# Gated feed-forward: new PSUM bank assignment for the up projection, its issue split around the down projection, and a later output evacuation

A Trainium2 kernel in raw Bass, reviewed for correctness before it was run.

## The reference

~~~python
import numpy as np
import jax
import jax.numpy as jnp
def _softmax(x, axis=-1):
    return jax.nn.softmax(x, axis=axis)
def _gelu(x):
    return jax.nn.gelu(x, approximate=True)
def _silu(x):
    return jax.nn.silu(x)
def _sigmoid(x):
    return jax.nn.sigmoid(x)
def _layernorm(x, axis=-1, eps=1e-05):
    m = jnp.mean(x, axis=axis, keepdims=True)
    v = jnp.var(x, axis=axis, keepdims=True)
    return (x - m) / jnp.sqrt(v + eps)
def _scatter_add(tgt, idx, src, axis=0):
    return tgt.at[idx].add(src)
def _segment_sum(src, seg, n):
    return jax.ops.segment_sum(src, seg, n)
kernel_name = 'mk_xattn_ffn_d2_seqx_r8_51dac0'
def setup_inputs(seed: int=0):
    np.random.seed(seed)
    _w = jnp.asarray
    def _rec_inputs():
        import jax
        import jax.numpy as jnp
        _rk = jax.random.key(seed)
        x = 7.22e-05 + 1 * jax.random.normal(jax.random.fold_in(_rk, 1), (128, 64, 128), jnp.float32)
        _lenS = 64 - jax.random.randint(jax.random.fold_in(_rk, 7), (128,), 0, max(1, 64 // 4) + 1, jnp.int32)
        _lenS2 = 64 - jax.random.randint(jax.random.fold_in(_rk, 8), (128,), 0, max(1, 64 // 4) + 1, jnp.int32)
        _ctx_1024P = jax.random.normal(jax.random.fold_in(_rk, 11), (128, 16, 128), jnp.float32)
        _ctx_1024c = jax.random.dirichlet(jax.random.fold_in(_rk, 511), 0.3 * jnp.ones((16,), jnp.float32), (128, 64))
        _ctx_1024t = jnp.einsum('bsk,bkd->bsd', _ctx_1024c, _ctx_1024P)
        _ctx_1024t = _ctx_1024t * jax.lax.rsqrt(jnp.mean(jnp.square(_ctx_1024t)) + 1e-12) * 0.953939
        ctx_1024 = 4.13588e-05 + 0.999923 * (_ctx_1024t + 0.3 * jax.random.normal(jax.random.fold_in(_rk, 611), (128, 64, 128), jnp.float32))
        return (x, ctx_1024)
    x, ctx_1024 = _rec_inputs()
    def _L0_xattn_setup():
        import jax, jax.numpy as jnp
        import numpy as np
        D_MODEL = 128
        N_HEADS = 16
        HEAD_DIM = D_MODEL // N_HEADS
        EPS = 1e-05
        def layer_norm(x, g, b):
            mu = jnp.mean(x, axis=-1, keepdims=True)
            var = jnp.mean(jnp.square(x - mu), axis=-1, keepdims=True)
            return (x - mu) * jax.lax.rsqrt(var + EPS) * g + b
        key = jax.random.key(seed)
        ks = jax.random.split(key, 16)
        B, S, D = (4, 256, D_MODEL)
        s = 1.0 / np.sqrt(D)
        inp = {'query': jax.random.normal(ks[0], (B, S, D), jnp.float32), 'key': jax.random.normal(ks[1], (B, S, D), jnp.float32), 'value': jax.random.normal(ks[2], (B, S, D), jnp.float32), 'Wq': jax.random.normal(ks[3], (D, D), jnp.float32) * s, 'bq': jnp.zeros((D,), jnp.float32), 'Wk': jax.random.normal(ks[4], (D, D), jnp.float32) * s, 'bk': jnp.zeros((D,), jnp.float32), 'Wv': jax.random.normal(ks[5], (D, D), jnp.float32) * s, 'bv': jnp.zeros((D,), jnp.float32), 'Wo': jax.random.normal(ks[6], (D, D), jnp.float32) * s, 'bo': jnp.zeros((D,), jnp.float32), 'Wg': jax.random.normal(ks[7], (D, 1), jnp.float32) * s, 'ln_q_g': jnp.ones((D,), jnp.float32), 'ln_q_b': jnp.zeros((D,), jnp.float32), 'ln_kv_g': jnp.ones((D,), jnp.float32), 'ln_kv_b': jnp.zeros((D,), jnp.float32), 'ln_o_g': jnp.ones((D,), jnp.float32), 'ln_o_b': jnp.zeros((D,), jnp.float32)}
        return inp
    _L0_xattn_all = _L0_xattn_setup()
    _L0_xattn_in = {k: v for k, v in _L0_xattn_all.items() if k in ('Wq', 'bq', 'Wk', 'bk', 'Wv', 'bv', 'Wo', 'bo', 'Wg', 'ln_q_g', 'ln_q_b', 'ln_kv_g', 'ln_kv_b', 'ln_o_g', 'ln_o_b')}
    del _L0_xattn_all
    def _L0_ffn_setup():
        import jax, jax.numpy as jnp
        import numpy as np
        D_IN, D_HID = (128, 512)
        def _ternary(key, shape):
            return jax.random.randint(key, shape, -1, 2).astype(jnp.float32)
        def _tlin(x, w, s):
            return jnp.einsum('bsi,oi->bso', x, w) * s
        key = jax.random.key(seed)
        ks = jax.random.split(key, 12)
        inv = lambda fan: 1.0 / np.sqrt(fan).astype(np.float32)
        return {'x': jax.random.normal(ks[0], (4, 256, D_IN), dtype=jnp.float32), 'w1_w': _ternary(ks[1], (D_HID, D_IN)), 'w1_s': jax.random.uniform(ks[2], (D_HID,), dtype=jnp.float32) * inv(D_IN), 'w2_w': _ternary(ks[3], (D_HID, D_IN)), 'w2_s': jax.random.uniform(ks[4], (D_HID,), dtype=jnp.float32) * inv(D_IN), 'h1_w': _ternary(ks[5], (D_HID, D_HID)), 'h1_s': jax.random.uniform(ks[6], (D_HID,), dtype=jnp.float32) * inv(D_HID), 'h2_w': _ternary(ks[7], (D_HID, D_HID)), 'h2_s': jax.random.uniform(ks[8], (D_HID,), dtype=jnp.float32) * inv(D_HID), 'w3_w': _ternary(ks[9], (D_IN, D_HID)), 'w3_s': jax.random.uniform(ks[10], (D_IN,), dtype=jnp.float32) * inv(D_HID)}
    _L0_ffn_all = _L0_ffn_setup()
    _L0_ffn_in = {k: v for k, v in _L0_ffn_all.items() if k in ('w1_w', 'w1_s', 'w2_w', 'w2_s', 'h1_w', 'h1_s', 'h2_w', 'h2_s', 'w3_w', 'w3_s')}
    del _L0_ffn_all
    def _L1_xattn_setup():
        import jax, jax.numpy as jnp
        import numpy as np
        D_MODEL = 128
        N_HEAD = 16
        def _split_heads(x):
            B, S, D = x.shape
            return x.reshape(B, S, N_HEAD, D // N_HEAD).transpose(0, 2, 1, 3)
        key = jax.random.key(seed)
        ks = jax.random.split(key, 11)
        B, S, D = (2, 256, D_MODEL)
        s = 1.0 / np.sqrt(D)
        inp = {'q': jax.random.normal(ks[0], (B, S, D), jnp.float32), 'k': jax.random.normal(ks[1], (B, S, D), jnp.float32), 'v': jax.random.normal(ks[2], (B, S, D), jnp.float32), 'w_q': jax.random.normal(ks[3], (D, D), jnp.float32) * s, 'b_q': jnp.zeros((D,), jnp.float32), 'w_k': jax.random.normal(ks[4], (D, D), jnp.float32) * s, 'b_k': jnp.zeros((D,), jnp.float32), 'w_v': jax.random.normal(ks[5], (D, D), jnp.float32) * s, 'b_v': jnp.zeros((D,), jnp.float32), 'w_o': jax.random.normal(ks[6], (D, D), jnp.float32) * s, 'b_o': jnp.zeros((D,), jnp.float32)}
        return inp
    _L1_xattn_all = _L1_xattn_setup()
    _L1_xattn_in = {k: v for k, v in _L1_xattn_all.items() if k in ('w_q', 'b_q', 'w_k', 'b_k', 'w_v', 'b_v', 'w_o', 'b_o')}
    del _L1_xattn_all
    def _L1_ffn_setup():
        import jax, jax.numpy as jnp
        import numpy as np
        HIDDEN = 128
        INTER = 512
        key = jax.random.key(seed)
        k1, k2, k3, k4, k5 = jax.random.split(key, 5)
        hidden_states = jax.random.normal(k1, (4, 256, HIDDEN), dtype=jnp.float32)
        W1 = jax.random.normal(k2, (HIDDEN, INTER), dtype=jnp.float32) * (1.0 / np.sqrt(HIDDEN))
        b1 = jax.random.normal(k3, (INTER,), dtype=jnp.float32) * 0.02
        W2 = jax.random.normal(k4, (INTER, HIDDEN), dtype=jnp.float32) * (1.0 / np.sqrt(INTER))
        b2 = jax.random.normal(k5, (HIDDEN,), dtype=jnp.float32) * 0.02
        return {'hidden_states': hidden_states, 'W1': W1, 'b1': b1, 'W2': W2, 'b2': b2}
    _L1_ffn_all = _L1_ffn_setup()
    _L1_ffn_in = {k: v for k, v in _L1_ffn_all.items() if k in ('W1', 'b1', 'W2', 'b2')}
    del _L1_ffn_all
    return {'x': x, 'ctx_1024': ctx_1024, 'L0_xattn_Wq': _L0_xattn_in['Wq'], 'L0_xattn_bq': _L0_xattn_in['bq'], 'L0_xattn_Wk': _L0_xattn_in['Wk'], 'L0_xattn_bk': _L0_xattn_in['bk'], 'L0_xattn_Wv': _L0_xattn_in['Wv'], 'L0_xattn_bv': _L0_xattn_in['bv'], 'L0_xattn_Wo': _L0_xattn_in['Wo'], 'L0_xattn_bo': _L0_xattn_in['bo'], 'L0_xattn_Wg': _L0_xattn_in['Wg'], 'L0_xattn_ln_q_g': _L0_xattn_in['ln_q_g'], 'L0_xattn_ln_q_b': _L0_xattn_in['ln_q_b'], 'L0_xattn_ln_kv_g': _L0_xattn_in['ln_kv_g'], 'L0_xattn_ln_kv_b': _L0_xattn_in['ln_kv_b'], 'L0_xattn_ln_o_g': _L0_xattn_in['ln_o_g'], 'L0_xattn_ln_o_b': _L0_xattn_in['ln_o_b'], 'L0_ffn_w1_w': _L0_ffn_in['w1_w'], 'L0_ffn_w1_s': _L0_ffn_in['w1_s'], 'L0_ffn_w2_w': _L0_ffn_in['w2_w'], 'L0_ffn_w2_s': _L0_ffn_in['w2_s'], 'L0_ffn_h1_w': _L0_ffn_in['h1_w'], 'L0_ffn_h1_s': _L0_ffn_in['h1_s'], 'L0_ffn_h2_w': _L0_ffn_in['h2_w'], 'L0_ffn_h2_s': _L0_ffn_in['h2_s'], 'L0_ffn_w3_w': _L0_ffn_in['w3_w'], 'L0_ffn_w3_s': _L0_ffn_in['w3_s'], 'L1_xattn_w_q': _L1_xattn_in['w_q'], 'L1_xattn_b_q': _L1_xattn_in['b_q'], 'L1_xattn_w_k': _L1_xattn_in['w_k'], 'L1_xattn_b_k': _L1_xattn_in['b_k'], 'L1_xattn_w_v': _L1_xattn_in['w_v'], 'L1_xattn_b_v': _L1_xattn_in['b_v'], 'L1_xattn_w_o': _L1_xattn_in['w_o'], 'L1_xattn_b_o': _L1_xattn_in['b_o'], 'L1_ffn_W1': _L1_ffn_in['W1'], 'L1_ffn_b1': _L1_ffn_in['b1'], 'L1_ffn_W2': _L1_ffn_in['W2'], 'L1_ffn_b2': _L1_ffn_in['b2']}
def reference(x, ctx_1024, L0_xattn_Wq, L0_xattn_bq, L0_xattn_Wk, L0_xattn_bk, L0_xattn_Wv, L0_xattn_bv, L0_xattn_Wo, L0_xattn_bo, L0_xattn_Wg, L0_xattn_ln_q_g, L0_xattn_ln_q_b, L0_xattn_ln_kv_g, L0_xattn_ln_kv_b, L0_xattn_ln_o_g, L0_xattn_ln_o_b, L0_ffn_w1_w, L0_ffn_w1_s, L0_ffn_w2_w, L0_ffn_w2_s, L0_ffn_h1_w, L0_ffn_h1_s, L0_ffn_h2_w, L0_ffn_h2_s, L0_ffn_w3_w, L0_ffn_w3_s, L1_xattn_w_q, L1_xattn_b_q, L1_xattn_w_k, L1_xattn_b_k, L1_xattn_w_v, L1_xattn_b_v, L1_xattn_w_o, L1_xattn_b_o, L1_ffn_W1, L1_ffn_b1, L1_ffn_W2, L1_ffn_b2):
    import jax
    import jax.numpy as jnp
    def _L0_xattn_ref(query, key, value, Wq, bq, Wk, bk, Wv, bv, Wo, bo, Wg, ln_q_g, ln_q_b, ln_kv_g, ln_kv_b, ln_o_g, ln_o_b):
        import jax, jax.numpy as jnp
        import numpy as np
        D_MODEL = 128
        N_HEADS = 16
        HEAD_DIM = D_MODEL // N_HEADS
        EPS = 1e-05
        def layer_norm(x, g, b):
            mu = jnp.mean(x, axis=-1, keepdims=True)
            var = jnp.mean(jnp.square(x - mu), axis=-1, keepdims=True)
            return (x - mu) * jax.lax.rsqrt(var + EPS) * g + b
        B, S, D = query.shape
        H, Hd = (N_HEADS, HEAD_DIM)
        scale = Hd ** (-0.5)
        qn = layer_norm(query, ln_q_g, ln_q_b)
        kn = layer_norm(key, ln_kv_g, ln_kv_b)
        vn = layer_norm(value, ln_kv_g, ln_kv_b)
        q = (qn @ Wq + bq).reshape(B, S, H, Hd)
        k = (kn @ Wk + bk).reshape(B, S, H, Hd)
        v = (vn @ Wv + bv).reshape(B, S, H, Hd)
        scores = jnp.einsum('bqhd,bkhd->bhqk', q, k) * scale
        attn = jax.nn.softmax(scores, axis=-1)
        out = jnp.einsum('bhqk,bkhd->bqhd', attn, v).reshape(B, S, D)
        out = out @ Wo + bo
        gate = jax.nn.sigmoid(qn @ Wg)
        out = gate * out
        out = layer_norm(out, ln_o_g, ln_o_b)
        return out
    def _L0_ffn_ref(x, w1_w, w1_s, w2_w, w2_s, h1_w, h1_s, h2_w, h2_s, w3_w, w3_s):
        import jax, jax.numpy as jnp
        import numpy as np
        D_IN, D_HID = (128, 512)
        def _ternary(key, shape):
            return jax.random.randint(key, shape, -1, 2).astype(jnp.float32)
        def _tlin(x, w, s):
            return jnp.einsum('bsi,oi->bso', x, w) * s
        h = jax.nn.silu(_tlin(x, w1_w, w1_s)) * _tlin(x, w2_w, w2_s)
        h = jax.nn.gelu(_tlin(h, h1_w, h1_s), approximate=False)
        h = jax.nn.gelu(_tlin(h, h2_w, h2_s), approximate=False)
        return _tlin(h, w3_w, w3_s)
    def _L1_xattn_ref(q, k, v, w_q, b_q, w_k, b_k, w_v, b_v, w_o, b_o):
        import jax, jax.numpy as jnp
        import numpy as np
        D_MODEL = 128
        N_HEAD = 16
        def _split_heads(x):
            B, S, D = x.shape
            return x.reshape(B, S, N_HEAD, D // N_HEAD).transpose(0, 2, 1, 3)
        qh = _split_heads(q @ w_q.T + b_q)
        kh = _split_heads(k @ w_k.T + b_k)
        vh = _split_heads(v @ w_v.T + b_v)
        d_k = qh.shape[-1]
        scores = jnp.einsum('bhqd,bhkd->bhqk', qh, kh) / jnp.sqrt(jnp.float32(d_k))
        attn = jax.nn.softmax(scores, axis=-1)
        out = jnp.einsum('bhqk,bhkd->bhqd', attn, vh)
        B, H, S, d = out.shape
        out = out.transpose(0, 2, 1, 3).reshape(B, S, H * d)
        return out @ w_o.T + b_o
    def _L1_ffn_ref(hidden_states, W1, b1, W2, b2):
        import jax, jax.numpy as jnp
        import numpy as np
        HIDDEN = 128
        INTER = 512
        h = jax.nn.relu(jnp.einsum('bsh,hi->bsi', hidden_states, W1) + b1)
        return jnp.einsum('bsi,ih->bsh', h, W2) + b2
    x = x + _L0_xattn_ref(_layernorm(x, axis=-1), ctx_1024, ctx_1024, L0_xattn_Wq, L0_xattn_bq, L0_xattn_Wk, L0_xattn_bk, L0_xattn_Wv, L0_xattn_bv, L0_xattn_Wo, L0_xattn_bo, L0_xattn_Wg, L0_xattn_ln_q_g, L0_xattn_ln_q_b, L0_xattn_ln_kv_g, L0_xattn_ln_kv_b, L0_xattn_ln_o_g, L0_xattn_ln_o_b)
    x = x + _L0_ffn_ref(_layernorm(x, axis=-1), L0_ffn_w1_w, L0_ffn_w1_s, L0_ffn_w2_w, L0_ffn_w2_s, L0_ffn_h1_w, L0_ffn_h1_s, L0_ffn_h2_w, L0_ffn_h2_s, L0_ffn_w3_w, L0_ffn_w3_s)
    x = x + _L1_xattn_ref(_layernorm(x, axis=-1), ctx_1024, ctx_1024, L1_xattn_w_q, L1_xattn_b_q, L1_xattn_w_k, L1_xattn_b_k, L1_xattn_w_v, L1_xattn_b_v, L1_xattn_w_o, L1_xattn_b_o)
    x = x + _L1_ffn_ref(_layernorm(x, axis=-1), L1_ffn_W1, L1_ffn_b1, L1_ffn_W2, L1_ffn_b2)
    return x
_drawn_inputs = setup_inputs
def setup_inputs(seed=0):
    import zlib
    import numpy as np
    out = dict(_drawn_inputs(seed))
    spreads = {'L0_xattn_bq': (0.0, 0.1),
     'L0_xattn_bk': (0.0, 0.1),
     'L0_xattn_bv': (0.0, 0.1),
     'L0_xattn_bo': (0.0, 0.1),
     'L0_xattn_ln_q_g': (1.0, 0.2),
     'L0_xattn_ln_q_b': (0.0, 0.1),
     'L0_xattn_ln_kv_g': (1.0, 0.2),
     'L0_xattn_ln_kv_b': (0.0, 0.1),
     'L0_xattn_ln_o_g': (1.0, 0.2),
     'L0_xattn_ln_o_b': (0.0, 0.1),
     'L1_xattn_b_q': (0.0, 0.1),
     'L1_xattn_b_k': (0.0, 0.1),
     'L1_xattn_b_v': (0.0, 0.1),
     'L1_xattn_b_o': (0.0, 0.1)}
    factors = {}
    for name, (base, spread) in spreads.items():
        noise = np.random.default_rng([zlib.crc32(name.encode()), seed]).standard_normal(out[name].shape)
        drawn = base * np.exp(spread * noise) if base else spread * noise
        out[name] = jnp.asarray(drawn.astype(out[name].dtype))
    for name, factor in factors.items():
        out[name] = (out[name] * factor).astype(out[name].dtype)
    return out
~~~

## The kernel before

This version passed the check below.

Parts that the change does not touch are left out, as marked.

~~~python
from contextlib import ExitStack
import concourse.bass as bass
from concourse import mybir
ALU = mybir.AluOpType
ACT = mybir.ActivationFunctionType
AX = mybir.AxisListType
F32 = mybir.dt.float32
F32R = mybir.dt.float32r
I32 = mybir.dt.int32
P = 128
EPS = 1e-5
HEADS = 16
HEAD_DIM = 8
SEQ = 64
PER_TILE = P // SEQ
PAIRS = HEADS // 2
PAIR_COLS = 32
UNROLL = 4
def wait(eng, sem, count):
    if isinstance(count, int) and count <= 0:
        return
    eng.wait_ge(sem, count)
def span(i, width):
    return slice(i * width, (i + 1) * width) if isinstance(i, int) else bass.ds(i * width, width)
class Steps:
    def __init__(self, total, lead, lag, unroll):
# ... lines 27 to 43 left out
def prepare(nc, t, a):
    with ExitStack() as ctx:
        def sb(name, shape, dt=F32):
            return ctx.enter_context(nc.sbuf_tensor(name, shape, dt))
        def sem(name):
            return ctx.enter_context(nc.semaphore(name))
# ... lines 50 to 60 left out
        ps = ctx.enter_context(nc.psum_tensor("prep_ps", [P, 4, 512], F32))
        ps_b = ctx.enter_context(nc.psum_tensor("prep_ps_b", [P, 512], F32))
        ps_r = ctx.enter_context(nc.psum_tensor("prep_ps_r", [P, 2, 512], F32))
# ... lines 64 to 76 left out
        XQ = 4
        NT = t.tiles // XQ
        GROUPS = [("w1", 0), ("w2", 0)] + [("h1", c) for c in range(4)] + [("h2", c) for c in range(4)] + [("w3", 0)]
        with nc.Block() as block:
# ... lines 81 to 152 left out
            def _(pe):
# ... lines 154 to 159 left out
                for g in range(11):
                    which = g if g < 2 else 2 if g < 6 else 3 if g < 10 else 4
                    pe.wait_ge(ld_raw[which], 64 if which in (2, 3) else 16)
                    if g >= 4:
                        pe.wait_ge(hi_taken, g - 3)
# ... lines 165 to 226 left out
def attention(nc, t, layer):
    gated = layer == 0
    T = t.tiles
# ... lines 230 to 232 left out
    with ExitStack() as ctx:
        def sb(name, shape, dt=F32):
            return ctx.enter_context(nc.sbuf_tensor(f"{name}{layer}", shape, dt))
        def psum(name, n=1):
            return ctx.enter_context(nc.psum_tensor(f"{name}{layer}", [P, 512 * n], F32))
        def sem(name):
            return ctx.enter_context(nc.semaphore(f"{name}{layer}"))
# ... lines 240 to 305 left out
        x_done = sem("x_done")
        closing_row = t.ln_o_b[:, :] if gated else t.bias_row[:, 1, :]
        NORMS = 2 if gated else 1
        def upto(count):
            return min(count, T) if isinstance(count, int) else count
        def rstd_step(j):
            return j + 6
        with nc.Block() as block:
# ... lines 314 to 392 left out
            def _(act):
                def step(j, u):
# ... lines 395 to 412 left out
                    if on(i):
# ... lines 414 to 421 left out
                        for h2 in range(2):
                            rows = slice(h2 * SEQ, (h2 + 1) * SEQ)
                            last = nc.scalar.activation(
                                t.v_by_pair[rows, s, :, h2 * HEAD_DIM:(h2 + 1) * HEAD_DIM],
# ... lines 426 to 485 left out
            def _(dve):
                def step(j, u):
                    k, f = j, j + 5
                    b, sb_ = j - 5, (u - 5) % UNROLL
                    c, sc = j - 3, (u - 3) % UNROLL
                    a, sa = j - 7, (u - 7) % UNROLL
                    sf = (u + 5) % UNROLL
                    sums = ps_in[:, 2 * P:4 * P].rearrange("p (m r) -> p m r", r=PAIR_COLS)
                    if gated and on(b):
                        wait(dve, y_done, b + 1)
                        wait(dve, x_done, b - 3)
                        nc.vector.tensor_tensor(y[:, sb_, :], ps_y[:, 0:P], t.bias_row[:, 0, :], ALU.add).then_inc(y_taken, 1)
                    if not gated and on(b):
                        wait(dve, y_done, b + 1)
                        wait(dve, biased, b + 1)
                        nc.vector.tensor_tensor(t.x[:, span(b, P)], ps_y[:, 0:P], t.x[:, span(b, P)], ALU.add).then_inc(y_taken, 1)
                    if on(c):
                        wait(dve, sums_back, c + 1)
                        wait(dve, in_t_taken, upto(j + 3))
                        nc.vector.reciprocal(rden[:, sc % 2, :, :], sums[:, :, 2 * HEAD_DIM:2 * HEAD_DIM + 2]).then_inc(rden_ready, 1)
                    if gated and on(b):
                        wait(dve, gate_exp_ready, b + 1)
                        nc.vector.tensor_scalar(gate[:, sb_:sb_ + 1], gate_exp[:, sb_:sb_ + 1], 1.0, None, ALU.add).then_inc(y_chain, 1)
                        wait(dve, y_taken, b + 1)
                        nc.vector.bn_stats(y_stats[:, :], y[:, sb_, :]).then_inc(y_chain, 1)
                    if on(c):
                        wait(dve, rden_ready, c + 1)
                        wait(dve, heads_t_done, c - 1)
                        nc.vector.tensor_tensor(heads_out[:, sc % 2, :].rearrange("p (m h d) -> p m h d", h=2, d=HEAD_DIM),
                                                sums[:, :, 0:2 * HEAD_DIM].rearrange("p m (h d) -> p m h d", d=HEAD_DIM),
                                                rden[:, sc % 2, :, :].unsqueeze(3).to_broadcast([P, PAIRS, 2, HEAD_DIM]),
                                                ALU.mult).then_inc(heads_ready, 1)
                    if gated and on(b):
                        wait(dve, y_chain, 5 * b + 2)
                        nc.vector.reciprocal(gate[:, sb_:sb_ + 1], gate[:, sb_:sb_ + 1]).then_inc(y_chain, 1)
                        nc.vector.bn_aggr(y_moments[:, sb_, :], y_stats[:, :]).then_inc(y_chain, 1)
                    if gated and on(a):
                        wait(dve, rstd_ready, rstd_step(j - 1))
                        wait(dve, x_done, a)
                        nc.vector.tensor_tensor(y_scale[:, 0:1], rstd[:, (sa + 3) % UNROLL, 2:3], gate[:, sa:sa + 1], ALU.mult)
                        nc.vector.scalar_tensor_tensor(out=y_gain[:, :], in0=y[:, sa, :], scalar=y_moments[:, sa, 0:1],
                                                       in1=t.ln_o_g[:, :], op0=ALU.subtract, op1=ALU.mult).then_inc(y2_chain, 1)
                    if gated and on(b):
                        wait(dve, y_chain, 5 * b + 4)
                        nc.vector.tensor_scalar(y_tmp[:, sb_:sb_ + 1], y_moments[:, sb_, 1:2], gate[:, sb_:sb_ + 1], gate[:, sb_:sb_ + 1],
                                                ALU.mult, ALU.mult).then_inc(y_chain, 1)
                    if on(f):
                        src = (t.x[:, span(f, P)], t.ctx[:, span(f, P)])
                        for n in range(NORMS):
                            last = nc.vector.bn_stats(stats[:, sf, n, :], src[n])
                        last.then_inc(ln_chain, 1)
                    if gated and on(a):
                        wait(dve, y2_chain, a + 1)
                        wait(dve, biased, a + 1)
                        nc.vector.scalar_tensor_tensor(out=t.x[:, span(a, P)], in0=y_gain[:, :], scalar=y_scale[:, 0:1],
                                                       in1=t.x[:, span(a, P)], op0=ALU.mult, op1=ALU.add).then_inc(x_done, 1)
                    if gated and on(b):
                        wait(dve, y_chain, 5 * b + 5)
                        wait(dve, rstd_ready, rstd_step(j - 3))
                        nc.vector.tensor_scalar(spread[:, (sb_ + 3) % UNROLL, 2:3], y_tmp[:, sb_:sb_ + 1], EPS, None,
                                                ALU.add).then_inc(y_spread_ready, 1)
                    if gated and on(k):
                        wait(dve, norm_ready, k + 1)
                        wait(dve, gate_exp_ready, k - 3)
                        nc.vector.tensor_tensor_reduce(out=gate_prod[:, :], in0=normed[:, u, 0, :], in1=t.gate_w[:, :],
                                                       scale=1.0, scalar=0.0, op0=ALU.mult, op1=ALU.add,
                                                       accum_out=gate_in[:, u:u + 1]).then_inc(z_ready, 1)
                    if on(k):
                        if on(f):
                            wait(dve, ln_chain, 2 * f + 1)
                            wait(dve, offset_ready, f - 3)
                        wait(dve, scores_done, k + 1)
                        nc.vector.tensor_reduce(out=top[:, u % 2, :], in_=ps_s[:, :].rearrange("p (h k) -> p h k", h=HEADS),
                                                op=ALU.max, axis=AX.X).then_inc(top_ready, 1)
                    if on(f):
                        if not on(k):
                            wait(dve, ln_chain, 2 * f + 1)
                            wait(dve, offset_ready, f - 3)
                        for n in range(NORMS):
                            last = nc.vector.bn_aggr(moments[:, sf, n, :], stats[:, sf, n, :])
                        last.then_inc(ln_chain, 1)
                    if on(j + 4):
                        wait(dve, rstd_ready, rstd_step(j - 1))
                        wait(dve, norm_ready, j + 1)
                        nc.vector.scalar_tensor_tensor(out=offset[:, u, 0:NORMS], in0=moments[:, u, 0:NORMS, 0], scalar=-1.0,
                                                       in1=rstd[:, u, 0:NORMS], op0=ALU.mult, op1=ALU.mult).then_inc(offset_ready, 1)
                    if on(f):
                        wait(dve, ln_chain, 2 * f + 2)
                        wait(dve, rstd_ready, rstd_step(j - 4))
                        if gated:
                            nc.vector.tensor_scalar(spread[:, sf, 0:1], moments[:, sf, 0, 1:2], 1.0 + EPS, EPS * EPS, ALU.mult, ALU.add)
                            nc.vector.tensor_scalar(spread[:, sf, 1:2], moments[:, sf, 1, 1:2], EPS, None, ALU.add).then_inc(spread_ready, 1)
                        else:
                            nc.vector.tensor_scalar(spread[:, sf, 0:1], moments[:, sf, 0, 1:2], EPS, None, ALU.add).then_inc(spread_ready, 1)
                    if on(k):
                        wait(dve, top_ready, k + 1)
                        wait(dve, prob_t_done, k - 1)
                        nc.vector.tensor_tensor(prob[:, u % 2, :].rearrange("p (h k) -> p h k", h=HEADS),
                                                ps_s[:, :].rearrange("p (h k) -> p h k", h=HEADS),
                                                top[:, u % 2, :].unsqueeze(2).to_broadcast([P, HEADS, SEQ]),
                                                ALU.subtract).then_inc(shifted, 1)
                steps.run(dve, step)
def split_products(nc, out, w_hi, w_lo, x_hi, x_lo, first, last):
    if w_lo is not None:
        nc.tensor.matmul(out, w_lo, x_hi, start=first, stop=False)
    nc.tensor.matmul(out, w_hi, x_lo, start=first and w_lo is None, stop=False)
    return nc.tensor.matmul(out, w_hi, x_hi, start=False, stop=last)
CHUNK_TILES = 4
CHUNK = CHUNK_TILES * P
def gated_feed_forward(nc, t):
    N = t.tiles // CHUNK_TILES
    steps = Steps(N, lead=2, lag=2, unroll=1)
    on = steps.on
    LEVELS = 3
    with ExitStack() as ctx:
        def sb(name, shape, dt=F32):
            return ctx.enter_context(nc.sbuf_tensor(f"g_{name}", shape, dt))
        def psum(name, n=1):
            return ctx.enter_context(nc.psum_tensor(f"g_{name}", [P, 512 * n], F32))
        def sem(name):
            return ctx.enter_context(nc.semaphore(f"g_{name}"))
        stats = sb("stats", [P, CHUNK_TILES, 6])
        moments = sb("moments", [P, CHUNK_TILES, 2])
        spread = sb("spread", [P, CHUNK_TILES])
        rstd = sb("rstd", [P, CHUNK_TILES])
        normed = sb("normed", [P, CHUNK_TILES, P])
        x_hi, x_lo = sb("x_hi", [P, CHUNK], F32R), sb("x_lo", [P, CHUNK], F32R)
        h = sb("h", [P, 2, CHUNK])
        silu = sb("silu", [P, 2, CHUNK])
        h_hi = [sb(f"h_hi{n}", [P, 4, CHUNK], F32R) for n in range(LEVELS)]
        h_lo = [sb(f"h_lo{n}", [P, 4, CHUNK], F32R) for n in range(LEVELS)]
        out_t = sb("out_t", [P, CHUNK])
        ps = psum("ps", 6)
        ps_in = psum("ps_in")
        ps_out = psum("ps_out")
        stats_chain = sem("stats_chain")
        spread_ready = sem("spread_ready")
        rstd_ready = sem("rstd_ready")
        norm_ready = sem("norm_ready")
        in_t_done = sem("in_t_done")
        x_hi_ready = sem("x_hi_ready")
        x_lo_ready = sem("x_lo_ready")
        done = [sem(f"done{n}") for n in range(LEVELS)]
        silu_ready = sem("silu_ready")
        act_ready = [sem(f"act_ready{n}") for n in range(LEVELS)]
        hi_ready = [sem(f"hi_ready{n}") for n in range(LEVELS)]
        lo_ready = [sem(f"lo_ready{n}") for n in range(LEVELS)]
        out_done = sem("out_done")
        out_taken = sem("out_taken")
        back_done = sem("back_done")
        x_done = sem("x_done")
        def bank(n):
            return ps[:, n * 512:(n + 1) * 512]
        with nc.Block() as block:
            @block.tensor
            def _(pe):
                def program(with_lo):
                    def w(g, cols):
                        return t.w_hi[:, g, cols], t.w_lo[:, g, cols] if with_lo else None
                    def turn_in(i):
                        if on(i):
                            wait(pe, norm_ready, i + 1)
                            wait(pe, x_lo_ready, i)
                            for k in range(CHUNK_TILES):
                                last = nc.tensor.transpose(ps_in[:, k * P:(k + 1) * P], normed[:, k, :], t.ident[:, :])
                            last.then_inc(in_t_done, 1)
                    def up(i):
                        if not on(i):
                            return
                        wait(pe, x_lo_ready, i + 1)
                        wait(pe, act_ready[1], 4 * i)
                        for o in range(4):
                            if o == 3:
                                wait(pe, act_ready[0], 4 * i + 1)
                            pair = 2 * (o % 3)
                            for g in range(2):
                                last = split_products(nc, bank(pair + g), *w(g, slice(o * P, (o + 1) * P)),
                                                      x_hi[:, :], x_lo[:, :], True, True)
                            last.then_inc(done[0], 1)
                    def middle(i, level):
                        if not on(i):
                            return
                        wait(pe, lo_ready[level - 1], 4 * i + 4)
                        for o in range(4):
                            if level == 1:
                                wait(pe, act_ready[2], 4 * (i - 1) + o + 1)
                            elif isinstance(i, int) and i + 1 >= N:
                                wait(pe, act_ready[1], 4 * i + o + 1)
                            else:
                                wait(pe, act_ready[0], 4 * (i + 1) + (4 if o < 2 else 2))
                            for c in range(4):
                                last = split_products(nc, bank(o), *w(2 + 4 * (level - 1) + c, slice(o * P, (o + 1) * P)),
                                                      h_hi[level - 1][:, c, :], h_lo[level - 1][:, c, :], c == 0, c == 3)
                            last.then_inc(done[level], 1)
                    def down(i):
                        if not on(i):
                            return
                        wait(pe, lo_ready[LEVELS - 1], 4 * i + 4)
                        wait(pe, x_done, i)
                        for c in range(4):
                            last = split_products(nc, ps_out[:, :], *w(10, slice(c * P, (c + 1) * P)),
                                                  h_hi[LEVELS - 1][:, c, :], h_lo[LEVELS - 1][:, c, :], c == 0, c == 3)
                        last.then_inc(out_done, 1)
                    def turn_back(i):
                        if on(i):
                            wait(pe, out_taken, i + 1)
                            for k in range(CHUNK_TILES):
                                last = nc.tensor.transpose(ps_out[:, k * P:(k + 1) * P], out_t[:, k * P:(k + 1) * P], t.ident[:, :])
                            last.then_inc(back_done, 1)
                    def step(j, u):
                        turn_in(j + 1)
                        middle(j, 1)
                        down(j - 1)
                        up(j + 1)
                        turn_back(j - 1)
                        middle(j, 2)
                    steps.run(pe, step)
                lo_bits = pe.value_load(t.lo_bits[0:1, 0:1].bitcast(I32))
                with pe.If(lo_bits):
                    program(with_lo=True)
                with pe.Else():
                    program(with_lo=False)
            @block.scalar
            def _(act):
                def hidden(i, level):
                    if not on(i):
                        return
                    for o in range(4):
                        wait(act, done[level], 4 * i + o + 1)
                        wait(act, lo_ready[level], 4 * i + o - 1)
                        if o < 2:
                            if level == 1:
                                wait(act, lo_ready[2], 4 * i)
                            elif isinstance(i, int) and i + 1 >= N:
                                wait(act, lo_ready[1], 4 * i + 4)
                            else:
                                wait(act, lo_ready[0], 4 * i + 8)
                        nc.scalar.activation(h[:, o % 2, :], bank(o), ACT.Gelu,
                                             scale=t.s[:, 1 + level, o:o + 1]).then_inc(act_ready[level], 1)
                        split_hi(i, level, o)
                def split_hi(i, level, o):
                    wait(act, act_ready[level], 4 * i + o + 1)
                    wait(act, *readers(i, level))
                    nc.scalar.activation(h_hi[level][:, o, :], h[:, o % 2, :], ACT.Copy).then_inc(hi_ready[level], 1)
                def readers(i, level):
                    if level == LEVELS - 1:
                        return out_done, i
                    return done[level + 1], 4 * i
                def take_in(i):
                    if on(i):
                        wait(act, in_t_done, i + 1)
                        wait(act, done[0], 4 * i)
                        nc.scalar.activation(x_hi[:, :], ps_in[:, :], ACT.Copy).then_inc(x_hi_ready, 1)
                def take_out(i):
                    if on(i):
                        wait(act, out_done, i + 1)
                        wait(act, back_done, i)
                        nc.scalar.activation(out_t[:, :], ps_out[:, :], ACT.Copy, scale=t.s3[:, 0:1]).then_inc(out_taken, 1)
                def silu_stage(i):
                    if not on(i):
                        return
                    for o in range(4):
                        wait(act, done[0], 4 * i + o + 1)
                        wait(act, act_ready[0], 4 * i + o - 1)
                        nc.scalar.activation(silu[:, o % 2, :], bank(2 * (o % 3)), ACT.Silu,
                                             scale=t.s[:, 0, o:o + 1]).then_inc(silu_ready, 1)
                        if o > 0:
                            split_hi(i, 0, o - 1)
                    split_hi(i, 0, 3)
                def step(j, u):
                    take_in(j + 1)
                    hidden(j, 1)
                    take_out(j - 1)
                    silu_stage(j + 1)
                    hidden(j, 2)
                steps.run(act, step)
            @block.gpsimd
            def _(pool):
                def step(j, u):
                    if on(j + 2):
                        wait(pool, spread_ready, j + 3)
                        wait(pool, norm_ready, j + 2)
                        nc.gpsimd.tensor_tensor(rstd[:, :], spread[:, :], t.minus_half[:, 0:CHUNK_TILES], ALU.pow).then_inc(rstd_ready, 1)
                steps.run(pool, step)
            @block.vector
            def _(dve):
                def split_lo(i, level, o):
                    wait(dve, hi_ready[level], 4 * i + o + 1)
                    nc.vector.tensor_tensor(h_lo[level][:, o, :], h[:, o % 2, :], h_hi[level][:, o, :].bitcast(F32),
                                            ALU.subtract).then_inc(lo_ready[level], 1)
                def measure(i):
                    for k in range(CHUNK_TILES):
                        last = nc.vector.bn_stats(stats[:, k, :], t.x[:, span(i * CHUNK_TILES + k, P)])
                    last.then_inc(stats_chain, 1)
                    wait(dve, stats_chain, 2 * i + 1)
                def moments_of(i):
                    for k in range(CHUNK_TILES):
                        last = nc.vector.bn_aggr(moments[:, k, :], stats[:, k, :])
                    last.then_inc(stats_chain, 1)
                    wait(dve, stats_chain, 2 * i + 2)
                    wait(dve, rstd_ready, i)
                    nc.vector.tensor_scalar(spread[:, :], moments[:, :, 1], EPS, None, ALU.add).then_inc(spread_ready, 1)
                def normalise(i):
                    if not on(i):
                        return
                    wait(dve, rstd_ready, i + 1)
                    wait(dve, in_t_done, i)
                    for k in range(CHUNK_TILES):
                        last = nc.vector.tensor_scalar(normed[:, k, :], t.x[:, span(i * CHUNK_TILES + k, P)], moments[:, k, 0:1],
                                                       rstd[:, k:k + 1], ALU.subtract, ALU.mult)
                    last.then_inc(norm_ready, 1)
                def split_in(i):
                    if on(i):
                        wait(dve, x_hi_ready, i + 1)
                        wait(dve, done[0], 4 * i)
                        nc.vector.tensor_tensor(x_lo[:, :], ps_in[:, :], x_hi[:, :].bitcast(F32), ALU.subtract).then_inc(x_lo_ready, 1)
                def product_stage(i):
                    if not on(i):
                        return
                    for o in range(4):
                        wait(dve, silu_ready, 4 * i + o + 1)
                        wait(dve, *((lo_ready[0], 4 * i + o - 1) if o > 1 else (lo_ready[1], 4 * i)))
                        nc.vector.scalar_tensor_tensor(out=h[:, o % 2, :], in0=bank(2 * (o % 3) + 1), scalar=t.s[:, 1, o:o + 1],
                                                       in1=silu[:, o % 2, :], op0=ALU.mult, op1=ALU.mult).then_inc(act_ready[0], 1)
                        if o > 0:
                            split_lo(i, 0, o - 1)
                    split_lo(i, 0, 3)
                def residual(i):
                    if on(i):
                        wait(dve, back_done, i + 1)
                        nc.vector.tensor_tensor(t.x[:, span(i, CHUNK)], ps_out[:, :], t.x[:, span(i, CHUNK)], ALU.add).then_inc(x_done, 1)
                def step(j, u):
                    split_in(j + 1)
                    if on(j + 2):
                        measure(j + 2)
                    if on(j):
                        split_lo(j, 1, 0)
                    if on(j + 2):
                        moments_of(j + 2)
                    if on(j):
                        for o in range(1, 4):
                            split_lo(j, 1, o)
                    product_stage(j + 1)
                    residual(j - 1)
                    normalise(j + 2)
                    if on(j):
                        for o in range(4):
                            split_lo(j, 2, o)
                steps.run(dve, step)
def plain_feed_forward(nc, t):
    N = t.tiles // CHUNK_TILES
    steps = Steps(N, lead=3, lag=3, unroll=2)
    on = steps.on
    with ExitStack() as ctx:
        def sb(name, shape, dt=F32):
            return ctx.enter_context(nc.sbuf_tensor(f"p_{name}", shape, dt))
        def psum(name, n=1):
            return ctx.enter_context(nc.psum_tensor(f"p_{name}", [P, 512 * n], F32))
        def sem(name):
            return ctx.enter_context(nc.semaphore(f"p_{name}"))
        stats = sb("stats", [P, 2, CHUNK_TILES, 6])
        moments = sb("moments", [P, 2, CHUNK_TILES, 2])
        spread = sb("spread", [P, 2, CHUNK_TILES])
        rstd = sb("rstd", [P, 2, CHUNK_TILES])
        normed = sb("normed", [P, 2, CHUNK_TILES, P])
        x_hi, x_lo = sb("x_hi", [P, 2, CHUNK], F32R), sb("x_lo", [P, 2, CHUNK], F32R)
        h = sb("h", [P, 2, CHUNK])
        h_hi, h_lo = sb("h_hi", [P, 2, 4, CHUNK], F32R), sb("h_lo", [P, 2, 4, CHUNK], F32R)
        out_t = sb("out_t", [P, 2, CHUNK])
        ps = psum("ps", 4)
        ps_in = psum("ps_in")
        ps_out = psum("ps_out", 2)
        ps_back = psum("ps_back")
        stats_chain = sem("stats_chain")
        spread_ready = sem("spread_ready")
        rstd_ready = sem("rstd_ready")
        norm_ready = sem("norm_ready")
        in_t_done = sem("in_t_done")
        x_hi_ready = sem("x_hi_ready")
        x_lo_ready = sem("x_lo_ready")
        up_done = sem("up_done")
        h_ready = sem("h_ready")
        hi_ready = sem("hi_ready")
        lo_ready = sem("lo_ready")
        out_done = sem("out_done")
        out_taken = sem("out_taken")
        back_done = sem("back_done")
        x_done = sem("x_done")
        stored = sem("stored")
        def bank(of, n):
            return of[:, n * 512:(n + 1) * 512]
        with nc.Block() as block:
            @block.tensor
            def _(pe):
                def step(j, u):
                    if on(j):
                        wait(pe, x_lo_ready, j + 1)
                        for o in range(4):
                            cols = slice(o * P, (o + 1) * P)
                            wait(pe, h_ready, 4 * (j - 1) + o + 1)
                            last = split_products(nc, bank(ps, o), t.f1_hi[:, 0, cols], t.f1_lo[:, 0, cols],
                                                  x_hi[:, u, :], x_lo[:, u, :], True, True)
                            last.then_inc(up_done, 1)
                    i, s = j + 1, 1 - u
                    if on(i):
                        wait(pe, norm_ready, i + 1)
                        wait(pe, x_lo_ready, i)
                        for k in range(CHUNK_TILES):
                            last = nc.tensor.transpose(ps_in[:, k * P:(k + 1) * P], normed[:, s, k, :], t.ident[:, :])
                        last.then_inc(in_t_done, 1)
                    i, s = j - 1, 1 - u
                    if on(i):
                        wait(pe, lo_ready, 4 * i + 4)
                        wait(pe, out_taken, i - 1)
                        for c in range(4):
                            cols = slice(c * P, (c + 1) * P)
                            last = split_products(nc, bank(ps_out, s), t.f1_hi[:, 1, cols], t.f1_lo[:, 1, cols],
                                                  h_hi[:, s, c, :], h_lo[:, s, c, :], c == 0, c == 3)
                        last.then_inc(out_done, 1)
                    i, s = j - 2, u
                    if on(i):
                        wait(pe, out_taken, i + 1)
                        wait(pe, x_done, i)
                        for k in range(CHUNK_TILES):
                            last = nc.tensor.transpose(ps_back[:, k * P:(k + 1) * P], out_t[:, s, k * P:(k + 1) * P], t.ident[:, :])
                        last.then_inc(back_done, 1)
                steps.run(pe, step)
            @block.scalar
            def _(act):
                def step(j, u):
                    i, s = j - 2, u
                    if on(i):
                        wait(act, out_done, i + 1)
                        wait(act, back_done, i - 1)
                        nc.scalar.activation(out_t[:, s, :], bank(ps_out, s), ACT.Identity, bias=t.b2[:, 0:1]).then_inc(out_taken, 1)
                    if on(j):
                        wait(act, out_done, j - 1)
                        for o in range(4):
                            wait(act, up_done, 4 * j + o + 1)
                            wait(act, lo_ready, 4 * j + o - 1)
                            nc.scalar.activation(h[:, o % 2, :], bank(ps, o), ACT.Relu, bias=t.b1[:, o:o + 1]).then_inc(h_ready, 1)
                            wait(act, h_ready, 4 * j + o + 1)
                            nc.scalar.activation(h_hi[:, u, o, :], h[:, o % 2, :], ACT.Copy).then_inc(hi_ready, 1)
                    i, s = j + 1, 1 - u
                    if on(i):
                        wait(act, in_t_done, i + 1)
                        wait(act, up_done, 4 * (i - 1))
                        nc.scalar.activation(x_hi[:, s, :], ps_in[:, :], ACT.Copy).then_inc(x_hi_ready, 1)
                steps.run(act, step)
            @block.gpsimd
            def _(pool):
                def step(j, u):
                    i, s = j + 3, 1 - u
                    if on(i):
                        wait(pool, spread_ready, i + 1)
                        wait(pool, norm_ready, i - 1)
                        nc.gpsimd.tensor_tensor(rstd[:, s, :], spread[:, s, :], t.minus_half[:, 0:CHUNK_TILES], ALU.pow).then_inc(rstd_ready, 1)
                steps.run(pool, step)
            @block.vector
            def _(dve):
                def split_lo(i, s, o):
                    wait(dve, hi_ready, 4 * i + o + 1)
                    nc.vector.tensor_tensor(h_lo[:, s, o, :], h[:, o % 2, :], h_hi[:, s, o, :].bitcast(F32),
                                            ALU.subtract).then_inc(lo_ready, 1)
                def step(j, u):
                    i, s = j - 3, 1 - u
                    if on(i):
                        wait(dve, back_done, i + 1)
                        nc.vector.tensor_tensor(t.x[:, span(i, CHUNK)], ps_back[:, :], t.x[:, span(i, CHUNK)], ALU.add).then_inc(x_done, 1)
                    i, s = j + 3, 1 - u
                    if on(i):
                        for k in range(CHUNK_TILES):
                            last = nc.vector.bn_stats(stats[:, s, k, :], t.x[:, span(i * CHUNK_TILES + k, P)])
# ... lines 959 to 1000 left out
def two_layer_xattn_ffn(nc, a, out):
    with ExitStack() as ctx:
        def sb(name, shape, dt=F32):
            return ctx.enter_context(nc.sbuf_tensor(name, shape, dt))
# ... lines 1005 to 1034 left out
def kernel(**inputs):
# ... lines 1036 to 1040 left out
    for name, value in inputs.items():
        array = np.ascontiguousarray(value)
        arrays[f"in_{name}"] = array
        args[name] = nc.dram_tensor(f"in_{name}", array.shape, mybir.dt.from_np(array.dtype), kind="ExternalInput").ap()
    x = inputs["x"]
    out = nc.dram_tensor("out_x", x.shape, F32, kind="ExternalOutput").ap()
# ... lines 1047 to 1050 left out
~~~

## The change

The change lets TensorE begin the next chunk's up projection while ScalarE is still draining the first hidden layer. The four up outputs are remapped so that the first uses banks 4 and 5, which the hidden layers never touch, and the others take banks 0-1, 2-3 and 4-5 as those become free. The down projection is issued between the two halves of the up projection, and ScalarE copies its result out after the second SiLU. The second hidden layer's waits are relaxed to the products that actually release each bank.

~~~diff
--- before.py
+++ after.py
@@ -635,8 +635,10 @@
         back_done = sem("back_done")
         x_done = sem("x_done")
         def bank(n):
             return ps[:, n * 512:(n + 1) * 512]
+        def pair(o):
+            return (4, 0, 2, 4)[o]
         with nc.Block() as block:
             @block.tensor
             def _(pe):
                 def program(with_lo):
@@ -648,19 +650,17 @@
                             wait(pe, x_lo_ready, i)
                             for k in range(CHUNK_TILES):
                                 last = nc.tensor.transpose(ps_in[:, k * P:(k + 1) * P], normed[:, k, :], t.ident[:, :])
                             last.then_inc(in_t_done, 1)
-                    def up(i):
+                    def up(i, outputs):
                         if not on(i):
                             return
                         wait(pe, x_lo_ready, i + 1)
-                        wait(pe, act_ready[1], 4 * i)
-                        for o in range(4):
-                            if o == 3:
-                                wait(pe, act_ready[0], 4 * i + 1)
-                            pair = 2 * (o % 3)
+                        for o in outputs:
+                            wait(pe, *((act_ready[0], 4 * i), (act_ready[1], 4 * i - 2),
+                                       (act_ready[1], 4 * i), (act_ready[0], 4 * i + 1))[o])
                             for g in range(2):
-                                last = split_products(nc, bank(pair + g), *w(g, slice(o * P, (o + 1) * P)),
+                                last = split_products(nc, bank(pair(o) + g), *w(g, slice(o * P, (o + 1) * P)),
                                                       x_hi[:, :], x_lo[:, :], True, True)
                             last.then_inc(done[0], 1)
                     def middle(i, level):
                         if not on(i):
@@ -671,9 +671,9 @@
                                 wait(pe, act_ready[2], 4 * (i - 1) + o + 1)
                             elif isinstance(i, int) and i + 1 >= N:
                                 wait(pe, act_ready[1], 4 * i + o + 1)
                             else:
-                                wait(pe, act_ready[0], 4 * (i + 1) + (4 if o < 2 else 2))
+                                wait(pe, act_ready[0], 4 * (i + 1) + (2 if o < 2 else 3))
                             for c in range(4):
                                 last = split_products(nc, bank(o), *w(2 + 4 * (level - 1) + c, slice(o * P, (o + 1) * P)),
                                                       h_hi[level - 1][:, c, :], h_lo[level - 1][:, c, :], c == 0, c == 3)
                             last.then_inc(done[level], 1)
@@ -694,10 +694,11 @@
                             last.then_inc(back_done, 1)
                     def step(j, u):
                         turn_in(j + 1)
                         middle(j, 1)
+                        up(j + 1, (0, 1))
                         down(j - 1)
-                        up(j + 1)
+                        up(j + 1, (2, 3))
                         turn_back(j - 1)
                         middle(j, 2)
                     steps.run(pe, step)
                 lo_bits = pe.value_load(t.lo_bits[0:1, 0:1].bitcast(I32))
@@ -740,24 +741,26 @@
                     if on(i):
                         wait(act, out_done, i + 1)
                         wait(act, back_done, i)
                         nc.scalar.activation(out_t[:, :], ps_out[:, :], ACT.Copy, scale=t.s3[:, 0:1]).then_inc(out_taken, 1)
-                def silu_stage(i):
+                def silu_stage(i, after):
                     if not on(i):
+                        take_out(after)
                         return
                     for o in range(4):
                         wait(act, done[0], 4 * i + o + 1)
                         wait(act, act_ready[0], 4 * i + o - 1)
-                        nc.scalar.activation(silu[:, o % 2, :], bank(2 * (o % 3)), ACT.Silu,
+                        nc.scalar.activation(silu[:, o % 2, :], bank(pair(o)), ACT.Silu,
                                              scale=t.s[:, 0, o:o + 1]).then_inc(silu_ready, 1)
                         if o > 0:
                             split_hi(i, 0, o - 1)
+                        if o == 1:
+                            take_out(after)
                     split_hi(i, 0, 3)
                 def step(j, u):
                     take_in(j + 1)
                     hidden(j, 1)
-                    take_out(j - 1)
-                    silu_stage(j + 1)
+                    silu_stage(j + 1, after=j - 1)
                     hidden(j, 2)
                 steps.run(act, step)
             @block.gpsimd
             def _(pool):
@@ -804,9 +807,9 @@
                         return
                     for o in range(4):
                         wait(dve, silu_ready, 4 * i + o + 1)
                         wait(dve, *((lo_ready[0], 4 * i + o - 1) if o > 1 else (lo_ready[1], 4 * i)))
-                        nc.vector.scalar_tensor_tensor(out=h[:, o % 2, :], in0=bank(2 * (o % 3) + 1), scalar=t.s[:, 1, o:o + 1],
+                        nc.vector.scalar_tensor_tensor(out=h[:, o % 2, :], in0=bank(pair(o) + 1), scalar=t.s[:, 1, o:o + 1],
                                                        in1=silu[:, o % 2, :], op0=ALU.mult, op1=ALU.mult).then_inc(act_ready[0], 1)
                         if o > 0:
                             split_lo(i, 0, o - 1)
                     split_lo(i, 0, 3)
~~~

## The check

The check is the build for the chip, then a run in the instruction-level simulator with its race detector on. The run must end, and the outputs must be finite and agree with the reference within bounds. The ways it can end:

A. it passes
B. a data race: two accesses to the same memory (SBUF, PSUM or DRAM) that nothing orders, a PSUM bank conflict among them
C. a semaphore race: a wait that different increments can meet, or an increment or clear that is not ordered with a wait and can change what the wait sees
D. deadlock or hang: instructions wait on each other for ever, whether the build finds the cycle, the simulator stops, or the run times out
E. NaN or inf turns up in an output or on the way
F. wrong values: finite, but they differ from the reference by more than the check allows
G. a read of memory that was never written or still holds another tile's data, or an access out of bounds
H. the build refuses the kernel: no space, an operand or instruction that the hardware rules do not allow, or a check of the builder such as low-precision accumulation
I. the chip stops the program with an error

## The review, before the run

The shared resources at risk are the six banks of `ps`, the bank of `ps_out`, and the order of waits on three in-order engines. Take step j with i = j+1. TensorE now runs middle(j,1), up(i) o=0,1, down(j-1), up(i) o=2,3, turn_back(j-1), middle(j,2).

**Bank map.** `return (4, 0, 2, 4)[o]` gives pairs 4-5, 0-1, 2-3, 4-5. The up matmuls, the SiLU read `bank(pair(o))` and the product read `bank(pair(o) + 1)` all use it. No stale `2 * (o % 3)` remains.

**Up writes against earlier readers.**
- o=0, banks 4-5: the last readers are SiLU and product o=3 of chunk i-1. That product brings `act_ready[0]` to 4(i-1)+4 = 4i, the value waited for. It had itself waited on `silu_ready`, so the ScalarE read is covered too.
- o=1, banks 0-1: last read by hidden(i-1,1) o=0,1. The count is 4(i-1)+2 = 4i-2, which matches.
- o=2, banks 2-3: hidden(i-1,1) o=2,3 reaches 4i, which matches.
- o=3, banks 4-5 again: product o=0 of the same chunk reaches 4i+1, which matches.
- For i=0 the counts 0, -2 and 0 are skipped by `wait`, and o=3 waits for 1.

**Middle level 2 (least trust, because its counts were lowered).** Banks 0-1 were last used by up o=1, and the product reading them gives 4(j+1)+2. Banks 2-3 were last used by up o=2, giving 4(j+1)+3. The code waits for exactly 2 for `o < 2` and 3 otherwise. At the last chunk, up is off and the branch on `act_ready[1]` covers hidden(j,1).

**Middle level 1.** The preceding user of banks 0-3 is middle(j-1,2), covered by `act_ready[2]`. At j=0 it is up(0), covered by `lo_ready[0] >= 4`, which follows every product.

**ps_out and out_t.** down(j-1) waits `x_done >= j-1`, so the previous residual has read the bank. take_out waits `out_done` and `back_done`; turn_back waits `out_taken`; residual waits `back_done`. Moving take_out changes none of these orders.

**Deadlock.**
- TensorE at down(j-1) needs `lo_ready[2] >= 4j` and `x_done >= j-1`, both from step j-1.
- ScalarE at take_out needs down(j-1), which TensorE issues after up o=0,1. Those two need the previous chunk's products and hidden(j,1) o=0,1.
- split_hi(i,0,0) before take_out needs product o=0, which needs only SiLU o=0 and the finished split_lo(j,1,·).
- SiLU o=2 needs up o=2, after down(j-1); down never waits for take_out(j-1).
- up o=3 needs product o=0, already reachable. turn_back needs take_out, which precedes SiLU o=2.
- VectorE reaches residual(j-1) after the products, and turn_back depends on nothing later on VectorE. No cycle.

**Edges.** When up is off at j=N-1 and j=N, `take_out(after)` in the early return still runs for N-2 and N-1. At j=-1, `after` is -2 and take_out does nothing. Each take_out runs once, so `out_taken` totals N.

**Other buffers.** x_hi/x_lo reuse waits `done[0] >= 4i`; up still adds four per chunk, in order. The `silu`, `h`, `h_hi` and `h_lo` waits are unchanged, and their producers keep their order. h_hi[2] is rewritten only after `out_done`, still issued earlier in the step.

**Semaphores.** Each has one incrementing engine and rises monotonically, so no wait can be met by a foreign increment.

**Numerics and build.** Accumulation order and start flags inside each output are unchanged. Each up matmul's output still fills one whole 512-column bank, matching the Trainium skill's PSUM page on one bank per matmul output. No memory is added. `4 * i - 2` is the same kind of expression as the existing `4 * i + o - 1`. Both branches of `pe.If` share the function.

Chances: A 93%, B 2%, C 0.5%, D 2%, E 0.5%, F 1%, G 0.5%, H 0.5%, I 0%.

Forecast: A

## The result

The version passed the check.

## Why

The version passed the check. No earlier attempt or run with a part left out is shown, so the reasons below come from the code.

**Banks 4 and 5, used twice per chunk.** `return (4, 0, 2, 4)[o]` puts up outputs 0 and 3 on the same pair.
- Output 3 waits for `(act_ready[0], 4 * i + 1)`. The first product of chunk i raises that count after it has read bank 5. That product had waited for `silu_ready`, so ScalarE's read of bank 4 is ordered as well. A count of 4 * i would let the matmul write while both readers are still possible.
- Output 0 waits for 4 * i. From the second chunk on, this is already implied: middle(j,1) waits `lo_ready[level - 1], 4 * i + 4` before it, and the last split follows all four products. For chunk 0 there is no earlier user.

**Banks 0 to 3, taken over from hidden layer 1.** Output 1 takes banks 0 and 1, output 2 takes banks 2 and 3. With i = j+1, hidden(j,1) outputs 0 and 1 bring `act_ready[1]` to 4(i-1)+2 = 4i-2, and outputs 2 and 3 bring it to 4i. Those are the two counts waited for. Using 4i-2 for output 2 as well would leave the Gelu reads of banks 2 and 3 unordered.

**Banks 0 to 3, handed on to hidden layer 2.** The count is now `(2 if o < 2 else 3)`. The second product releases banks 0 and 1, and the third releases banks 2 and 3. Had the old 2 been kept for outputs 2 and 3 beside the new 2 for outputs 0 and 1, nothing would have ordered the third SiLU and product before the matmul into those banks. Keeping the old 4 for outputs 0 and 1 would have been safe but later; TensorE passes it before outputs 2 and 3, so it would have covered them too. In the last chunk up(N) is absent, and the `act_ready[1]` branch covers the Gelu reads.

**One map for writer and readers.** The matmul, the SiLU and the product all call `pair(o)`. A leftover `bank(2 * (o % 3) + 1)` in the product would read bank 1 for output 0, where the map puts nothing of that output.

**The moved copy of `ps_out`.** In TensorE order, up outputs 0 and 1 come first, then down(j-1), then up outputs 2 and 3, then turn_back(j-1). In ScalarE order, SiLU 0, SiLU 1 and split_hi 0 come first, then take_out(j-1), then SiLU 2. take_out waits for down. What `silu_stage` does before it waits for up outputs 0 and 1, the products up to the first of chunk i, and `done[1]` at 4i from middle(j,1). All of these are reachable before down. down itself waits on `lo_ready[2]` and `x_done` counts from VectorE's previous step.

A cycle would arise if take_out stood before SiLU 0 while down stood after up output 3. Up output 3 would wait for a product that needs SiLU 0, and SiLU 0 would sit behind a take_out waiting for down (not run).

**Ends of the loop.** When up is off, the early return still calls `take_out(after)`. Without that call, `out_taken` would stop short and turn_back(N-2) would wait for ever.

Most of the `Steps` class is among the lines left out, so its trip range is inferred. Nothing shown says whether the new order is faster, nor which branch of `pe.If` the run took.

## On a chip

By the Trainium skill's PSUM page, the hardware does not arbitrate when two engines touch one bank in the same 32-partition quadrant; it raises an error and data can be wrong. The code's waits order whole banks, which should carry over, but no chip run and no timing is shown.

## The review in hindsight

The forecast was right. The deciding step was to name, for each bank, the last reader before each new write and turn it into a count: 4i-2 for banks 0 and 1, 4i for banks 2 and 3, 4i+1 for the second use of banks 4 and 5, then 2 and 3 for hidden layer 2. The second was to lay out TensorE's and ScalarE's orders around `take_out(after)`, the early return included.

There are two small flaws. It gave level 2 the least trust "because its counts were lowered", but of the two written counts only the one for `o < 2` fell, from 4 to 2; the other rose from 2 to 3. Safety needs that rise because banks 2 and 3 now hold up output 2 instead of output 1, and the old 4, which TensorE passed before outputs 2 and 3, no longer stands in front of them. In effect the wait before those outputs fell from 4 to 3, so the phrase is wrong only of the written number.

In the deadlock part it said that split_hi(i,0,0) "needs product o=0" and left out the other wait, `wait(act, *readers(i, level))`, which is `done[1]` at 4i. TensorE issues middle(j,1) before the up outputs, so that wait is met, but it belonged in the trace because take_out now stands behind it.

## What to carry to other kernels

When PSUM banks are remapped, list for each bank the order of writers and readers over one full step, and check that every wait, or an earlier one on the same in-order engine, reaches the increment of the last reader on each engine that reads the bank. When one wait is relaxed, a later wait on the same engine that it used to cover may have to rise. When an evacuation is moved behind other work on an in-order engine, trace every wait that now stands before it, and the trips in which the surrounding stage is switched off.
